# A change to a kernel

A Trainium2 kernel in Tile for eight cores. Each change is traced through the code before it is run; then its result is given, and at the end why.

## The inputs

From the reference program:

~~~python
kernel_name = 'mk_macaron_d1_jaxref_r8_542a7a'
_drawn_inputs = setup_float32
def setup_float32(seed: int=0):
    np.random.seed(seed)
    _w = jnp.asarray
    def _L0_attn_setup():
        import jax, jax.numpy as jnp
        import numpy as np
        B, L, D, H = (4, 128, 128, 16)
        HD = D // H
        MAX_LEN = 128
        SCALE = HD ** 0.5
        def _rel_idx(seq_len):
            r = jnp.arange(seq_len)
            dist = r[None, :] - r[:, None]
            return jnp.clip(dist, -MAX_LEN, MAX_LEN) + MAX_LEN
        key = jax.random.key(0)
        ks = jax.random.split(key, 7)
        sd = 1.0 / np.sqrt(D)
        x = jax.random.normal(ks[0], (B, L, D), dtype=jnp.float32)
        Wq = jax.random.normal(ks[1], (D, D), dtype=jnp.float32) * sd
        Wk = jax.random.normal(ks[2], (D, D), dtype=jnp.float32) * sd
        Wv = jax.random.normal(ks[3], (D, D), dtype=jnp.float32) * sd
        Wo = jax.random.normal(ks[4], (D, D), dtype=jnp.float32) * sd
        pek = jax.random.normal(ks[5], (2 * MAX_LEN + 1, HD), dtype=jnp.float32) / np.sqrt(HD)
        pev = jax.random.normal(ks[6], (2 * MAX_LEN + 1, HD), dtype=jnp.float32) / np.sqrt(HD)
        return {'x': x, 'Wq': Wq, 'Wk': Wk, 'Wv': Wv, 'Wo': Wo, 'pek': pek, 'pev': pev}
    _L0_attn_in = _L0_attn_setup()
    def _L0_ffn_setup():
        import jax, jax.numpy as jnp
        import numpy as np
        B, S, D = (4, 512, 128)
        DD = 4 * D
        N_EXPERTS = 8
        CAPACITY = 1.0
        LN_EPS = 1e-05
        key = jax.random.key(0)
        ks = jax.random.split(key, 8)
        s1 = 1.0 / np.sqrt(D)
        s2 = 1.0 / np.sqrt(DD)
        return {'x': jax.random.normal(ks[0], (B, S, D), jnp.float32), 'gate_w': jax.random.normal(ks[1], (N_EXPERTS, D), jnp.float32) * 0.02, 'ln_w': jnp.ones((D,), jnp.float32), 'ln_b': jnp.zeros((D,), jnp.float32), 'fc1s': jax.random.normal(ks[2], (N_EXPERTS, DD, D), jnp.float32) * s1, 'b1s': jax.random.normal(ks[3], (N_EXPERTS, DD), jnp.float32) * s1, 'fc2s': jax.random.normal(ks[4], (N_EXPERTS, D, DD), jnp.float32) * s2, 'b2s': jax.random.normal(ks[5], (N_EXPERTS, D), jnp.float32) * s2}
    _L0_ffn_in = _L0_ffn_setup()
    _d = {'L0_attn_x': _L0_attn_in['x'], 'L0_attn_Wq': _L0_attn_in['Wq'], 'L0_attn_Wk': _L0_attn_in['Wk'], 'L0_attn_Wv': _L0_attn_in['Wv'], 'L0_attn_Wo': _L0_attn_in['Wo'], 'L0_attn_pek': _L0_attn_in['pek'], 'L0_attn_pev': _L0_attn_in['pev'], 'L0_ffn_gate_w': _L0_ffn_in['gate_w'], 'L0_ffn_ln_w': _L0_ffn_in['ln_w'], 'L0_ffn_ln_b': _L0_ffn_in['ln_b'], 'L0_ffn_fc1s': _L0_ffn_in['fc1s'], 'L0_ffn_b1s': _L0_ffn_in['b1s'], 'L0_ffn_fc2s': _L0_ffn_in['fc2s'], 'L0_ffn_b2s': _L0_ffn_in['b2s']}
    _x0 = _d['L0_attn_x']
    _d['L0_attn_x'] = jax.random.normal(jax.random.fold_in(jax.random.key(0), 1), (16, 256, 128), dtype=_x0.dtype)
    del _x0
    return _d
def setup_float32(seed=0):
    import zlib
    import numpy as np
    out = dict(_drawn_inputs(seed))
    spreads = {'L0_ffn_ln_w': (1.0, 0.6), 'L0_ffn_ln_b': (0.0, 0.8)}
    factors = {'L0_ffn_b1s': 8.0, 'L0_ffn_b2s': 8.0}
    for name, (base, spread) in spreads.items():
        noise = np.random.default_rng([zlib.crc32(name.encode()), seed]).standard_normal(out[name].shape)
        drawn = base * np.exp(spread * noise) if base else spread * noise
        out[name] = jnp.asarray(drawn.astype(out[name].dtype))
    for name, factor in factors.items():
        out[name] = (out[name] * factor).astype(out[name].dtype)
    return out
def setup_inputs():
    return {k: jnp.asarray(v).astype(jnp.bfloat16) for k, v in setup_float32(0).items()}
~~~

## The kernel

This version passes the check below. Lines that stand in the diff are not repeated here, as marked.

~~~python
import numpy as np
import concourse.bass as bass
from concourse import mybir
F32 = mybir.dt.float32
BF = mybir.dt.bfloat16
ACT = mybir.ActivationFunctionType
ALU = mybir.AluOpType
AX = mybir.AxisListType
GROUPS = [list(range(8))]
# ... lines 10 to 174 stand in the diff
        nc.tensor.transpose(tp[:, i * 128:(i + 1) * 128], xn[:, i, :], k.idf[:])
# ... lines 176 to 187 stand in the diff
    mx = wk.tile([128, 4], F32, name="mx", tag="mx")
    nc.vector.tensor_reduce(mx[:], lg[:], axis=AX.X, op=ALU.max)
    ex = wk.tile([128, 4, 8], F32, name="ex", tag="ex")
    nc.vector.tensor_tensor(ex[:], lg[:], bcast(mx[:], 2, 8), op=ALU.subtract)
    nc.scalar.activation(ex[:], ex[:], ACT.Exp)
    sm = wk.tile([128, 4], F32, name="sm_", tag="sm_")
    nc.vector.tensor_reduce(sm[:], ex[:], axis=AX.X, op=ALU.add)
    nc.vector.reciprocal(sm[:], sm[:])
    p = wk.tile([128, 8, 4], F32, name="p", tag="p")
    nc.vector.tensor_tensor(p[:], ex[:].rearrange("p i e -> p e i"), bcast(sm[:], 1, 8), op=ALU.mult)
    pTp = ps.tile([32, 128], F32, name="pTp", tag="sm")
# ... lines 199 to 204 stand in the diff
        inc = cc.remote_dma_broadcast_einops(rcv[:], pT[:], remote_sem=s, rearrange="R (S a) t -> S R (a t)", sizes={"a": 4})
        cc.wait_inc(s, inc, acquire=[rcv[:]])
    srp = ps.tile([128, 512], F32, name="srp", tag="sm")
    nc.tensor.matmul(srp[:], lhsT=k.sel[:], rhs=rcv[:], start=True, stop=True)
    sr = wk.tile([128, 512], F32, name="sr", tag="sr")
    nc.vector.tensor_copy(sr[:], srp[:])
    lo = wk.tile([128, ROUNDS + 1], F32, name="lo", tag="lo")
    th = wk.tile([128, ROUNDS + 1], F32, name="th", tag="th")
    nc.vector.memset(lo[:, 0:1], 0.0)
    nc.vector.tensor_copy(th[:, 0:1], k.jst[:, 0:1])
    cn = wk.tile([128, ROUNDS], F32, name="cn", tag="cn")
    ge = wk.tile([128, ROUNDS], BF, name="ge", tag="ge")
    ljs = wk.tile([128, ROUNDS], F32, name="ljs", tag="ljs")
    for r in range(ROUNDS):
        step = float(WAYS) ** -(r + 1)
        jk = wk.tile([128, 512], BF, name="jk", tag="jk")
        nc.vector.tensor_scalar(jk[:], sr[:], th[:, r:r + 1], None, op0=ALU.is_ge, op1=ALU.add, accum_out=cn[:, r:r + 1])
        c = ps.tile([128, 2], F32, name="c", tag="sm")
        nc.tensor.matmul(c[:, 0:1], lhsT=k.blk[:], rhs=cn[:, r:r + 1], start=True, stop=True)
        if r + 1 < ROUNDS:
            nc.vector.tensor_tensor(ljs[:, r:r + 1], lo[:, r:r + 1], k.jst[:, r + 1:r + 2], op=ALU.add)
        nc.vector.tensor_scalar(ge[:, r:r + 1], c[:, 0:1], 511.5, None, op0=ALU.is_ge)
        n = ps.tile([128, 2], F32, name="n", tag="sm")
        nc.tensor.matmul(n[:, 0:1], lhsT=k.eighth[:], rhs=ge[:, r:r + 1], start=True, stop=True)
        if r + 1 < ROUNDS:
            nc.vector.tensor_scalar(th[:, r + 1:r + 2], n[:, 0:1], step, ljs[:, r:r + 1], op0=ALU.mult, op1=ALU.add)
        nc.vector.tensor_scalar(lo[:, r + 1:r + 2], n[:, 0:1], step, lo[:, r:r + 1], op0=ALU.mult, op1=ALU.add)
    tr = wk.tile([1, 8], F32, name="tr", tag="tr")
    with tc.collective(replica_groups=GROUPS, shared_outs=[tr[:]], sems=1) as cc:
        (s,) = cc.sems
        inc = cc.remote_dma_broadcast_einops(tr[:], lo[0:1, ROUNDS:ROUNDS + 1], remote_sem=s, repeat="R p c -> S p (R c)")
        cc.wait_inc(s, inc, acquire=[tr[:]])
    tb = ps.tile([128, 8], F32, name="tb", tag="sm")
    nc.tensor.matmul(tb[:], lhsT=k.ones1[:], rhs=tr[:], start=True, stop=True)
# ... lines 239 to 382 stand in the diff
    k.nc, k.tc, k.ins = nc, tc, ins
    with (
        tc.tile_pool(name="cst", bufs=1) as cst,
        tc.tile_pool(name="stg", bufs=1) as stg,
        tc.tile_pool(name="wk", bufs=1) as wk,
        tc.tile_pool(name="ps", bufs=2, space=bass.MemoryType.PSUM) as ps,
# ... lines 389 to 410 stand in the diff
~~~

## The check

Each version is built for the chip and then run in the instruction-level simulator with its race detector on. The run must end, and the outputs must be finite and agree with the reference within bounds. A version can fail by a data race, a semaphore race, a deadlock, NaN or inf, wrong values, a read of memory that it has not written, or a refusal by the build. The simulator fills memory that was never written with NaN and refuses most reads of bytes that still belong to an earlier tile. Tile gives a tile its slot at its first write; tiles of one tag take their slots in the order in which the code first writes them, while other ready work may be reordered; a deadlock over slots is found when the kernel is built. The race detector takes semaphore waits and drains, with what follows from them, as order. Queue order serves between TensorE's matmuls and transposes, except in the row-tile case below; on another engine it does not order a compute instruction's write after an earlier compute instruction's read, whatever the distance. It also counts as data races, when nothing orders them, two engines on one PSUM bank and 32-partition quadrant, reads included; two matmuls from different row tiles of one tiling mode into one bank and quadrant; and two Pool instructions in which different Q7 cores both read or both write the same 16 partitions, the cores being counted from each operand's start partition. A wait on an engine's compute instruction covers its earlier compute instructions. Most reads of SBUF or PSUM bytes last written under another tensor's name are refused, padding included.

## Change 1, to the kernel above

~~~diff
--- before.py
+++ after.py
@@ -10,165 +10,177 @@
 EPS = 1e-5
 ROUNDS = 6
 WAYS = 17
+STAGE = 3
+CORES = ("core_a", "core_b", "hbm")
 def input_shard_spec():
-    return {"L0_attn_x": (("core_a", "core_b", "hbm"), None, None)}
+    return {
+        "L0_attn_x": (CORES, None, None),
+        "L0_ffn_fc1s": (CORES, None, None),
+        "L0_ffn_fc2s": (CORES, None, None),
+    }
 class Ctx:
     pass
 def bcast(ap, dim, n):
-    return ap.unsqueeze(dim).broadcast_to(
-        list(ap.shape[:dim]) + [n] + list(ap.shape[dim:])
-    )
+    return ap.unsqueeze(dim).broadcast_to(list(ap.shape[:dim]) + [n] + list(ap.shape[dim:]))
 def setup(k):
-    nc, cst, stg, ps = k.nc, k.cst, k.stg, k.ps
-    ins = k.ins
+    nc, tc, cst, stg, ps, ins = k.nc, k.tc, k.cst, k.stg, k.ps, k.ins
     k.x_sb = cst.tile([128, 4, 128], BF, name="x_sb")
-    nc.sync.dma_start(out=k.x_sb[:], in_=ins["L0_attn_x"].rearrange("b (h p) d -> p (b h) d", p=128))
-    k.gw_sb = cst.tile([8, 128], BF, name="gw_sb")
-    nc.sync.dma_start(out=k.gw_sb[:], in_=ins["L0_ffn_gate_w"][:, :])
-    fc1n = stg.tile([128, 8, 4, 128], BF, name="fc1n")
-    v1 = ins["L0_ffn_fc1s"].rearrange("e (a p) d -> p e a d", p=128)
-    for q in range(4):
-        (nc.scalar if q % 2 else nc.sync).dma_start(out=fc1n[:, 2 * q:2 * q + 2], in_=v1[:, 2 * q:2 * q + 2])
-    lnwb = stg.tile([2, 128], BF, name="lnwb")
-    nc.scalar.dma_start(out=lnwb[0:1, :], in_=ins["L0_ffn_ln_w"][:].unsqueeze(0))
-    nc.scalar.dma_start(out=lnwb[1:2, :], in_=ins["L0_ffn_ln_b"][:].unsqueeze(0))
-    b1n = stg.tile([32, 128], BF, name="b1n")
-    nc.scalar.dma_start(out=b1n[:], in_=ins["L0_ffn_b1s"].rearrange("e (a p) -> (e a) p", p=128))
-    fc2n = stg.tile([128, 8, 512], BF, name="fc2n")
-    v2 = ins["L0_ffn_fc2s"].rearrange("e d f -> d e f")
-    for q in range(2):
-        nc.sync.dma_start(out=fc2n[:, 4 * q:4 * q + 4], in_=v2[:, 4 * q:4 * q + 4])
-    k.b2bc = cst.tile([128, 8, 128], BF, name="b2bc")
-    nc.sync.dma_start(out=k.b2bc[:], in_=ins["L0_ffn_b2s"][:, :].unsqueeze(0).broadcast_to([128, 8, 128]))
+    nc.sync.dma_start(out=k.x_sb[:], in_=ins["L0_attn_x"].rearrange("b (q i) d -> (b q) i d", i=4))
+    gln = stg.tile([10, 128], BF, name="gln")
+    nc.scalar.dma_start(out=gln[0:8, :], in_=ins["L0_ffn_gate_w"][:, :])
+    nc.scalar.dma_start(out=gln[8:9, :], in_=ins["L0_ffn_ln_w"][:].unsqueeze(0))
+    nc.scalar.dma_start(out=gln[9:10, :], in_=ins["L0_ffn_ln_b"][:].unsqueeze(0))
+    fc1n = stg.tile([128, 4, 128], BF, name="fc1n")
+    nc.sync.dma_start(out=fc1n[:], in_=ins["L0_ffn_fc1s"].rearrange("e (p a) d -> (e p) a d", a=4))
+    fc2n = stg.tile([128, 512], BF, name="fc2n")
+    nc.sync.dma_start(out=fc2n[:], in_=ins["L0_ffn_fc2s"].rearrange("e d f -> (e d) f"))
+    b1n = stg.tile([8, 512], BF, name="b1n")
+    nc.scalar.dma_start(out=b1n[:], in_=ins["L0_ffn_b1s"][:, :])
+    b2n = stg.tile([8, 128], BF, name="b2n")
+    nc.scalar.dma_start(out=b2n[:], in_=ins["L0_ffn_b2s"][:, :])
     wn = {}
     for n in ("Wq", "Wk", "Wv", "Wo"):
         wn[n] = stg.tile([128, 128], BF, name="n" + n)
         nc.sync.dma_start(out=wn[n][:], in_=ins["L0_attn_" + n][:, :])
-    pekn = stg.tile([128, 2, 8], BF, name="pekn")
-    nc.sync.dma_start(out=pekn[:], in_=ins["L0_attn_pek"][0:256, :].rearrange("(t p) d -> p t d", p=128))
-    pev = ins["L0_attn_pev"]
-    ext = nc.dram_tensor("pev_ext", [400, 8], BF)
-    nc.sync.dma_start(out=ext[127:383, :], in_=pev[0:256, :])
-    nc.sync.dma_start(out=ext[0:127, :], in_=pev[0:1, :].broadcast_to([127, 8]))
-    nc.sync.dma_start(out=ext[383:400, :], in_=pev[0:17, :])
-    k.PVS = cst.tile([128, 2080], BF, name="PVS")
-    ea = ext[:, :]
-    src = bass.AP(tensor=ea.tensor, offset=ea.offset, ap=[[8, 128], [1, 2080]])
-    nc.sync.dma_start(out=k.PVS[:], in_=src)
+    tab = nc.dram_tensor("pe_tab", [2, 387, 8], BF)
+    for t, n in enumerate(("L0_attn_pek", "L0_attn_pev")):
+        nc.sync.dma_start(out=tab[t, 130:387, :], in_=ins[n][:, :])
+        nc.sync.dma_start(out=tab[t, 0:130, :], in_=ins[n][0:1, :].broadcast_to([130, 8]))
+    ekn = stg.tile([128, 3, 32], BF, name="ekn")
+    pvn = stg.tile([128, 2048], BF, name="pvn")
+    ta = tab[:, :, :]
+    nc.sync.dma_start(out=ekn[:], in_=bass.AP(tensor=ta.tensor, offset=ta.offset, ap=[[8, 128], [1024, 3], [1, 32]]))
+    nc.sync.dma_start(out=pvn[:], in_=bass.AP(tensor=ta.tensor, offset=ta.offset + 387 * 8 + 24, ap=[[8, 128], [1, 2048]]))
     k.idf = cst.tile([128, 128], F32, name="idf")
     nc.gpsimd.memset(k.idf[:], 0.0)
     nc.gpsimd.affine_select(k.idf[:], k.idf[:], pattern=[[-1, 128]], compare_op=ALU.not_equal, fill=1.0, base=0, channel_multiplier=1)
     k.idb = cst.tile([128, 128], BF, name="idb")
     nc.vector.tensor_copy(k.idb[:], k.idf[:])
-    k.mhalf = cst.tile([128, 4], F32, name="mhalf")
+    k.mhalf = cst.tile([128, 8], F32, name="mhalf")
     nc.vector.memset(k.mhalf[:], -0.5)
-    k.sel = cst.tile([8, 128], F32, name="sel")
-    nc.vector.tensor_copy(k.sel[:].rearrange("r (j s) -> r j s", s=8), bcast(k.idf[0:8, 0:8], 1, 16))
-    k.blk = cst.tile([128, 128], F32, name="blk")
-    nc.gpsimd.memset(k.blk[:], 1.0)
-    bv = k.blk[:].rearrange("p (j s) -> p j s", s=8)
-    nc.gpsimd.affine_select(bv, bv, pattern=[[-8, 16], [0, 8]], compare_op=ALU.is_ge, fill=0.0, base=0, channel_multiplier=1)
-    nc.gpsimd.affine_select(bv, bv, pattern=[[8, 16], [0, 8]], compare_op=ALU.is_ge, fill=0.0, base=7, channel_multiplier=-1)
-    k.eighth = cst.tile([128, 128], BF, name="eighth")
-    nc.vector.memset(k.eighth[:], 0.125)
-    k.ones1 = cst.tile([1, 128], F32, name="ones1")
-    nc.vector.memset(k.ones1[:], 1.0)
-    jint = stg.tile([128, 1], mybir.dt.int32, name="jint")
-    nc.gpsimd.iota(jint[:], pattern=[[0, 1]], base=8, channel_multiplier=1)
-    nc.vector.tensor_scalar(jint[:], jint[:], 3, None, op0=ALU.logical_shift_right)
-    jf = stg.tile([128, 1], F32, name="jf")
-    nc.vector.tensor_copy(jf[:], jint[:])
-    k.jst = cst.tile([128, ROUNDS], F32, name="jst")
-    for r in range(ROUNDS):
-        nc.vector.tensor_scalar(k.jst[:, r:r + 1], jf[:], float(WAYS) ** -(r + 1), None, op0=ALU.mult)
-    def tps(dst, src, rows, cols, scalar=None):
+    def tps(dst, src, rows, cols):
         t = ps.tile([cols, rows], BF, name="tp", tag="sm")
         nc.tensor.transpose(t[:], src, k.idb[0:rows, 0:rows])
         nc.vector.tensor_copy(dst, t[:])
-    k.gwT = cst.tile([128, 8], F32, name="gwT")
-    tps(k.gwT[:], k.gw_sb[:], 8, 128)
-    k.lnT = cst.tile([128, 2], F32, name="lnT")
-    tps(k.lnT[:], lnwb[:], 2, 128)
-    k.b1T = cst.tile([128, 32], F32, name="b1T")
-    tps(k.b1T[:], b1n[:], 32, 128)
-    k.fc1T = cst.tile([128, 32, 128], BF, name="fc1T")
-    k.fc2T = cst.tile([128, 32, 128], BF, name="fc2T")
-    for q in range(4):
-        t = ps.tile([128, 8, 128], BF, name="tp1", tag="mid")
-        for j in range(8):
-            nc.tensor.transpose(t[:, j, :], fc1n[:, 2 * q + j // 4, j % 4, :], k.idb[:])
-        nc.scalar.copy(k.fc1T[:, 8 * q:8 * q + 8, :], t[:])
-    def late():
-        for q in range(4):
-            t = ps.tile([128, 8, 128], BF, name="tp2", tag="mid")
-            for j in range(8):
-                nc.tensor.transpose(t[:, j, :], fc2n[:, 2 * q + j // 4, (j % 4) * 128:(j % 4) * 128 + 128], k.idb[:])
-            nc.vector.tensor_copy(k.fc2T[:, 8 * q:8 * q + 8, :], t[:])
-    k.late_fc2 = late
-    def late_attn():
-        k.WqT = cst.tile([128, 128], BF, name="WqT")
-        k.WkT = cst.tile([128, 128], BF, name="WkT")
-        k.WvT = cst.tile([128, 128], BF, name="WvT")
-        for w, n in ((k.WqT, "Wq"), (k.WkT, "Wk"), (k.WvT, "Wv")):
-            tps(w[:], wn[n][:], 128, 128)
-        woe = stg.tile([128, 16, 32], BF, name="woe")
-        nc.gpsimd.memset(woe[:], 0.0)
-        nc.gpsimd.tensor_copy(woe[:, :, 0:8], wn["Wo"][:].rearrange("o (h d) -> o h d", d=8))
-        woe4 = stg.tile([128, 16, 4, 32], BF, name="woe4")
-        nc.gpsimd.tensor_copy(woe4[:], bcast(woe[:], 2, 4))
-        k.WoR = cst.tile([128, 16, 128], BF, name="WoR")
-        for q in range(4):
-            t = ps.tile([128, 4, 128], F32, name="tw", tag="sm")
+    gl = cst.tile([128, 10], F32, name="gl")
+    tps(gl[:], gln[:], 10, 128)
+    k.gwT, k.lnT = gl[:, 0:8], gl[:, 8:10]
+    def weights():
+        w1 = stg.tile([128, 512], BF, name="w1")
+        w2 = stg.tile([128, 512], BF, name="w2")
+        k.W1 = cst.tile([128, 8, 512], BF, name="W1")
+        k.W2 = cst.tile([128, 8, 512], BF, name="W2")
+        t1 = ps.tile([128, 4, 128], BF, name="t1", tag="mid")
+        for a in range(4):
+            nc.tensor.transpose(t1[:, a, :], fc1n[:, a, :], k.idb[:])
+        nc.scalar.copy(w1[:], t1[:].rearrange("p a f -> p (a f)"))
+        t2 = ps.tile([128, 4, 128], BF, name="t2", tag="mid")
+        f2 = fc2n[:].rearrange("d (p a) -> d a p", a=4)
+        for a in range(4):
+            nc.tensor.transpose(t2[:, a, :], f2[:, a, :], k.idb[:])
+        nc.scalar.copy(w2[:], t2[:].rearrange("p a f -> p (a f)"))
+        with tc.collective(replica_groups=GROUPS, shared_outs=[k.W1[:], k.W2[:]], sems=2) as cc:
+            s1, s2 = cc.sems
+            i1 = cc.remote_dma_broadcast_einops(k.W1[:], w1[:], remote_sem=s1, repeat="R p f -> S p R f")
+            i2 = cc.remote_dma_broadcast_einops(k.W2[:], w2[:], remote_sem=s2, repeat="R p f -> S p R f")
+            cc.wait_inc(s1, i1, acquire=[k.W1[:]])
+            cc.wait_inc(s2, i2, acquire=[k.W2[:]])
+    k.weights = weights
+    def tables():
+        k.sel = cst.tile([8, 128], F32, name="sel")
+        nc.vector.tensor_copy(k.sel[:].rearrange("r (j s) -> r j s", s=8), bcast(k.idf[0:8, 0:8], 1, 16))
+        k.blk = cst.tile([128, 128], F32, name="blk")
+        nc.gpsimd.memset(k.blk[:], 1.0)
+        bv = k.blk[:].rearrange("p (j s) -> p j s", s=8)
+        nc.gpsimd.affine_select(bv, bv, pattern=[[-8, 16], [0, 8]], compare_op=ALU.is_ge, fill=0.0, base=0, channel_multiplier=1)
+        nc.gpsimd.affine_select(bv, bv, pattern=[[8, 16], [0, 8]], compare_op=ALU.is_ge, fill=0.0, base=7, channel_multiplier=-1)
+        k.blb = cst.tile([128, 128], BF, name="blb")
+        nc.vector.tensor_copy(k.blb[:], k.blk[:])
+        k.eighth = cst.tile([128, 128], BF, name="eighth")
+        nc.vector.memset(k.eighth[:], 0.125)
+        k.ones1 = cst.tile([1, 128], F32, name="ones1")
+        nc.vector.memset(k.ones1[:], 1.0)
+        jint = stg.tile([128, 1], mybir.dt.int32, name="jint")
+        nc.gpsimd.iota(jint[:], pattern=[[0, 1]], base=8, channel_multiplier=1)
+        nc.vector.tensor_scalar(jint[:], jint[:], 3, None, op0=ALU.logical_shift_right)
+        jf = stg.tile([128, 1], F32, name="jf")
+        nc.vector.tensor_copy(jf[:], jint[:])
+        k.jst = cst.tile([128, ROUNDS], F32, name="jst")
+        for r in range(ROUNDS):
+            nc.vector.tensor_scalar(k.jst[:, r:r + 1], jf[:], float(WAYS) ** -(r + 1), None, op0=ALU.mult)
+    k.tables = tables
+    def biases():
+        k.b1T = cst.tile([128, 4, 8], F32, name="b1T")
+        tb1 = ps.tile([128, 4, 8], BF, name="tb1", tag="mid")
+        b1v = b1n[:].rearrange("e (p a) -> e a p", a=4)
+        for a in range(4):
+            nc.tensor.transpose(tb1[:, a, :], b1v[:, a, :], k.idb[0:8, 0:8])
+        nc.vector.tensor_copy(k.b1T[:], tb1[:])
+        im = stg.tile([32, 4], F32, name="im")
+        nc.vector.tensor_reduce(im[:], k.idf[0:32, 0:32].rearrange("p (e i) -> p i e", i=4), axis=AX.X, op=ALU.max)
+        b2p = ps.tile([32, 128], F32, name="b2p", tag="mid")
+        rep = stg.tile([8, 32], BF, name="rep")
+        nc.vector.tensor_copy(rep[:].rearrange("p (e i) -> p e i", i=4), bcast(k.idf[0:8, 0:8], 2, 4))
+        nc.tensor.matmul(b2p[:], lhsT=rep[:], rhs=b2n[:], start=True, stop=True)
+        k.b2x = cst.tile([32, 4, 128], BF, name="b2x")
+        for i in range(4):
+            nc.vector.tensor_scalar(k.b2x[:, i, :], b2p[:], im[:, i:i + 1], None, op0=ALU.mult)
+    k.biases = biases
+    def attn_consts():
+        for n in ("Wq", "Wk", "Wv", "Wo"):
+            t = cst.tile([128, 128], BF, name=n + "T")
+            setattr(k, n + "T", t)
+            tps(t[:], wn[n][:], 128, 128)
+        k.mcol = cst.tile([128, 4], F32, name="mcol")
+        hm = k.blk[:].rearrange("p (h s) -> p h s", s=8)[:, :, 0]
+        nc.vector.tensor_reduce(k.mcol[:], hm.rearrange("p (g j) -> p j g", j=4), axis=AX.X, op=ALU.max)
+        bm = stg.tile([128, 2], F32, name="bm")
+        nc.vector.tensor_reduce(bm[:], hm.rearrange("p (r b s) -> p b r s", b=2, s=2), axis=AX.XY, op=ALU.max)
+        k.WqR = cst.tile([128, 16, 4, 8], BF, name="WqR")
+        nc.gpsimd.tensor_copy(k.WqR[:], bcast(k.WqT[:].rearrange("p (h d) -> p h d", d=8), 2, 4))
+        ek4 = stg.tile([128, 3, 4, 32], BF, name="ek4")
+        nc.gpsimd.tensor_copy(ek4[:], bcast(ekn[:], 2, 4))
+        k.EK = cst.tile([128, 384], BF, name="EK")
+        for t_ in range(3):
+            tps(k.EK[:, 128 * t_:128 * t_ + 128], ek4[:, t_].rearrange("p g d -> p (g d)"), 128, 128)
+        wor = stg.tile([128, 8, 8, 16], BF, name="wor")
+        nc.gpsimd.tensor_copy(wor[:], bcast(wn["Wo"][:].rearrange("o (h d) -> o d h", d=8), 2, 8))
+        k.WoZ = cst.tile([128, 2, 8, 128], BF, name="WoZ")
+        for dq in range(2):
+            t = ps.tile([128, 4, 128], BF, name="tz", tag="mid")
             for j in range(4):
-                nc.tensor.matmul(t[:, j, :], lhsT=woe4[:, 4 * q + j].rearrange("o g d -> o (g d)"), rhs=k.idb[:], start=True, stop=True)
-            nc.vector.tensor_copy(k.WoR[:, 4 * q:4 * q + 4, :], t[:])
-        pr = stg.tile([128, 2, 16, 8], BF, name="pr")
-        nc.vector.tensor_copy(pr[:], bcast(pekn[:], 2, 16))
-        k.EK = cst.tile([128, 384], BF, name="EK")
-        for t_ in range(2):
-            tps(k.EK[:, 127 + 128 * t_:255 + 128 * t_], pr[:, t_].rearrange("p r d -> p (r d)"), 128, 128)
-        nc.vector.tensor_copy(k.EK[:, 0:127], k.EK[:, 127:128].broadcast_to([128, 127]))
-        k.mcol = cst.tile([128, 4], F32, name="mcol")
-        nc.vector.tensor_reduce(k.mcol[:], k.blk[:].rearrange("p (g j s) -> p j g s", j=4, s=8), axis=AX.XY, op=ALU.max)
-        k.MB = cst.tile([128, 32, 16], BF, name="MB")
-        idr = stg.tile([128, 16], BF, name="idr")
-        nc.vector.memset(idr[:], 0.0)
-        for g in range(4):
-            nc.vector.tensor_copy(idr[32 * g:32 * g + 32, :], k.idb[32 * g:32 * g + 32, 32 * g:32 * g + 16])
-        nc.vector.tensor_copy(k.MB[:], bcast(idr[:], 1, 32))
-        k.MA = cst.tile([128, 2, 128], BF, name="MA")
-        nc.gpsimd.memset(k.MA[:], 0.0)
-        nc.gpsimd.affine_select(k.MA[:], k.MA[:], pattern=[[16, 2], [-1, 128]], compare_op=ALU.is_ge, fill=-1e30, base=0, channel_multiplier=1)
-        k.onesb = cst.tile([128, 32], BF, name="onesb")
-        nc.vector.memset(k.onesb[:], 1.0)
-        k.V = cst.tile([128, 4, 160], BF, name="V")
-        nc.gpsimd.memset(k.V[:], 0.0)
-    k.late_attn = late_attn
-def layernorm_stats(k, x, tag):
+                nc.tensor.transpose(t[:, j, :], wor[:, 4 * dq + j].rearrange("o c h -> o (c h)"), k.idb[:])
+            for b in range(2):
+                nc.vector.tensor_scalar(k.WoZ[:, b, 4 * dq:4 * dq + 4, :], t[:], bm[:, b:b + 1], None, op0=ALU.mult)
+        k.PVS = cst.tile([128, 64, 33], BF, name="PVS")
+        nc.gpsimd.memset(k.PVS[:, :, 32:33], 1.0)
+        nc.gpsimd.tensor_copy(k.PVS[:, :, 0:32], pvn[:].rearrange("p (c m) -> p c m", m=32))
+        k.V1 = cst.tile([128, 4, 16, 9], BF, name="V1")
+        nc.gpsimd.memset(k.V1[:, :, :, 8:9], 1.0)
+    k.attn_consts = attn_consts
+def stats(k, x, two):
     nc, wk = k.nc, k.wk
-    st = wk.tile([128, 4, 6], F32, name="bst", tag="bst" + tag)
-    mv = wk.tile([128, 4, 2], F32, name="bmv", tag="bmv" + tag)
+    st = wk.tile([128, 4, 6], F32, name="bst", tag="bst")
+    mv = wk.tile([128, 4, 2], F32, name="bmv", tag="bmv")
     for i in range(4):
         nc.vector.bn_stats(st[:, i, :], x[:, i, :])
     for i in range(4):
         nc.vector.bn_aggr(mv[:, i, :], st[:, i, :])
-    ve = wk.tile([128, 4], F32, name="ve", tag="ve" + tag)
-    nc.vector.tensor_scalar(ve[:], mv[:, :, 1], EPS, None, op0=ALU.add)
-    rs = wk.tile([128, 4], F32, name="rs", tag="rs" + tag)
-    nc.gpsimd.tensor_tensor(rs[:], ve[:], k.mhalf[:], op=ALU.pow)
+    ve = wk.tile([128, 2, 4], F32, name="ve", tag="ve")
+    nc.vector.tensor_scalar(ve[:, 0], mv[:, :, 1], EPS, None, op0=ALU.add)
+    n = 1
+    if two:
+        nc.vector.scalar_tensor_tensor(ve[:, 1], ve[:, 0], EPS, mv[:, :, 1], op0=ALU.mult, op1=ALU.add)
+        n = 2
+    rs = wk.tile([128, 2, 4], F32, name="rs", tag="rs")
+    nc.gpsimd.tensor_tensor(rs[:, 0:n].rearrange("p a b -> p (a b)"), ve[:, 0:n].rearrange("p a b -> p (a b)"), k.mhalf[:, 0:4 * n], op=ALU.pow)
     return mv, rs
-def ffn(k, x, xout, tag):
+def ffn(k, x, xout, first):
     nc, tc, wk, ps = k.nc, k.tc, k.wk, k.ps
-    mv, rs = layernorm_stats(k, x, tag)
+    mv, rs = stats(k, x, True)
     xn = wk.tile([128, 4, 128], F32, name="xn", tag="xn")
     for i in range(4):
-        nc.vector.tensor_scalar(xn[:, i, :], x[:, i, :], mv[:, i, 0:1], rs[:, i:i + 1], op0=ALU.subtract, op1=ALU.mult)
-    v2 = wk.tile([128, 4], F32, name="v2", tag="v2")
-    nc.vector.tensor_tensor(v2[:], rs[:], rs[:], op=ALU.mult)
-    nc.vector.tensor_tensor(v2[:], v2[:], mv[:, :, 1], op=ALU.mult)
-    nc.vector.tensor_scalar(v2[:], v2[:], EPS, None, op0=ALU.add)
-    rs2 = wk.tile([128, 4], F32, name="rs2", tag="rs2")
-    nc.gpsimd.tensor_tensor(rs2[:], v2[:], k.mhalf[:], op=ALU.pow)
+        nc.vector.tensor_scalar(xn[:, i, :], x[:, i, :], mv[:, i, 0:1], rs[:, 0, i:i + 1], op0=ALU.subtract, op1=ALU.mult)
     xnT = wk.tile([128, 512], F32, name="xnT", tag="xnT")
     tp = ps.tile([128, 512], F32, name="tpx", tag="sm")
     for i in range(4):
@@ -176,12 +188,12 @@
     nc.scalar.copy(xnT[:], tp[:])
     lg = ps.tile([128, 4, 8], F32, name="lg", tag="sm")
     for i in range(4):
-        nc.tensor.matmul(lg[:, i, :], lhsT=xnT[:, i * 128:(i + 1) * 128], rhs=k.gwT[:], start=True, stop=True)
+        nc.tensor.matmul(lg[:, i, :], lhsT=xnT[:, i * 128:(i + 1) * 128], rhs=k.gwT, start=True, stop=True)
     yn = wk.tile([128, 4, 128], BF, name="yn", tag="yn")
     for i in range(4):
-        nc.vector.tensor_scalar(yn[:, i, :], xn[:, i, :], rs2[:, i:i + 1], None, op0=ALU.mult)
+        nc.vector.tensor_scalar(yn[:, i, :], x[:, i, :], mv[:, i, 0:1], rs[:, 1, i:i + 1], op0=ALU.subtract, op1=ALU.mult)
     yT = wk.tile([128, 512], BF, name="yT", tag="yT")
-    tpy = ps.tile([128, 512], BF, name="tpy", tag="sm")
+    tpy = ps.tile([128, 512], BF, name="tpy", tag="mid")
     for i in range(4):
         nc.tensor.transpose(tpy[:, i * 128:(i + 1) * 128], yn[:, i, :], k.idb[:])
     nc.vector.tensor_scalar(yT[:], tpy[:], k.lnT[:, 0:1], k.lnT[:, 1:2], op0=ALU.mult, op1=ALU.add)
@@ -199,6 +211,8 @@
     nc.tensor.transpose(pTp[:], p[:].rearrange("p e i -> p (e i)"), k.idf[:])
     pT = wk.tile([32, 128], F32, name="pT", tag="pT")
     nc.vector.tensor_copy(pT[:], pTp[:])
+    if first:
+        k.tables()
     rcv = wk.tile([8, 512], F32, name="rcv", tag="rcv")
     with tc.collective(replica_groups=GROUPS, shared_outs=[rcv[:]], sems=1) as cc:
         (s,) = cc.sems
@@ -239,144 +253,169 @@
     w = wk.tile([128, 8, 4], F32, name="w", tag="w")
     nc.vector.tensor_tensor(w[:], p[:], bcast(tb[:], 2, 4), op=ALU.is_ge)
     nc.vector.tensor_tensor(w[:], w[:], p[:], op=ALU.mult)
-    hT = k.hT
+    wTp = ps.tile([32, 128], F32, name="wTp", tag="sm")
+    nc.tensor.transpose(wTp[:], w[:].rearrange("p e i -> p (e i)"), k.idf[:])
+    wT = wk.tile([32, 128], BF, name="wT", tag="wT")
+    nc.vector.tensor_copy(wT[:], wTp[:])
+    dg = wk.tile([128, 8, 4, 128], BF, name="dg", tag="dg")
+    for e in range(8):
+        for i in range(4):
+            eng = nc.gpsimd if e % 2 == 0 else nc.vector
+            eng.tensor_scalar(dg[:, e, i], k.idb[:], w[:, e, i:i + 1], None, op0=ALU.mult)
+    base = wk.tile([128, 4, 128], F32, name="base", tag="base")
+    nc.vector.scalar_tensor_tensor(base[:], xn[:], 0.5, x[:], op0=ALU.mult, op1=ALU.add)
+    if first:
+        k.biases()
     oe = wk.tile([128, 8, 4, 128], BF, name="oe", tag="oe")
-    if k.late_fc2 is not None:
-        pass
     for e in range(8):
+        hT = wk.tile([128, 4, 512], BF, name="hT", tag="hT", bufs=3)
         for fp in range(2):
             h = ps.tile([128, 2, 512], F32, name="h", tag="big")
             for j in range(2):
-                f = 2 * fp + j
-                nc.tensor.matmul(h[:, j, :], lhsT=k.fc1T[:, e * 4 + f, :], rhs=yT[:], start=True, stop=True)
+                a = 2 * fp + j
+                nc.tensor.matmul(h[:, j, :], lhsT=k.W1[:, e, 128 * a:128 * a + 128], rhs=yT[:], start=True, stop=True)
             for j in range(2):
-                f = 2 * fp + j
-                nc.scalar.activation(hT[:, e, f, :], h[:, j, :], ACT.Gelu_apprx_tanh, bias=k.b1T[:, e * 4 + f:e * 4 + f + 1])
-        if e == 0 and k.late_fc2 is not None:
-            k.late_fc2()
-            k.late_fc2 = None
+                a = 2 * fp + j
+                nc.scalar.activation(hT[:, a, :], h[:, j, :], ACT.Gelu_apprx_tanh, bias=k.b1T[:, a, e:e + 1])
         o = ps.tile([128, 4, 128], F32, name="o", tag="mid")
+        for a in range(4):
+            for i in range(4):
+                nc.tensor.matmul(o[:, i, :], lhsT=hT[:, a, i * 128:(i + 1) * 128], rhs=k.W2[:, e, 128 * a:128 * a + 128],
+                                 start=(a == 0 and i == 0), stop=(a == 3), skip_group_check=True)
+        nc.vector.tensor_copy(oe[:, e], o[:])
+    acc = ps.tile([128, 4, 128], F32, name="acc", tag="sm")
+    for i in range(4):
+        nc.tensor.matmul(acc[:, i, :], lhsT=wT[:], rhs=k.b2x[:, i, :], start=(i == 0), stop=False, skip_group_check=True)
+    for e in range(8):
         for i in range(4):
-            for f in range(4):
-                nc.tensor.matmul(o[:, i, :], lhsT=hT[:, e, f, i * 128:(i + 1) * 128], rhs=k.fc2T[:, e * 4 + f, :], start=(f == 0), stop=(f == 3))
-        nc.vector.tensor_tensor(oe[:, e], o[:], bcast(k.b2bc[:, e, :], 1, 4), op=ALU.add)
-    if k.late_attn is not None:
-        k.late_attn()
-        k.late_attn = None
-    base = wk.tile([128, 4, 128], F32, name="base", tag="base")
-    nc.vector.scalar_tensor_tensor(base[:], xn[:], 0.5, x[:], op0=ALU.mult, op1=ALU.add)
-    acc = ps.tile([128, 4, 128], F32, name="acc", tag="mid")
-    for i in range(4):
-        for e in range(8):
-            dg = wk.tile([128, 128], BF, name="dg", tag="dg", bufs=8)
-            if e % 2 == 0:
-                nc.vector.tensor_scalar(dg[:], k.idb[:], w[:, e, i:i + 1], None, op0=ALU.mult)
-            else:
-                nc.scalar.activation(dg[:], k.idb[:], ACT.Copy, scale=w[:, e, i:i + 1])
-            nc.tensor.matmul(acc[:, i, :], lhsT=dg[:], rhs=oe[:, e, i, :], start=(e == 0), stop=(e == 7))
+            nc.tensor.matmul(acc[:, i, :], lhsT=dg[:, e, i], rhs=oe[:, e, i, :], start=False, stop=(e == 7), skip_group_check=True)
     nc.vector.scalar_tensor_tensor(xout[:], acc[:], 0.5, base[:], op0=ALU.mult, op1=ALU.add)
 def attention(k, x, xout):
     nc, wk, ps = k.nc, k.wk, k.ps
-    mv, rs = layernorm_stats(k, x, "a")
+    mv, rs = stats(k, x, False)
     xb = wk.tile([128, 4, 128], BF, name="xb", tag="yn")
     for i in range(4):
-        nc.vector.tensor_scalar(xb[:, i, :], x[:, i, :], mv[:, i, 0:1], rs[:, i:i + 1], op0=ALU.subtract, op1=ALU.mult)
-    tpx = ps.tile([128, 512], BF, name="tpa", tag="sm")
+        nc.vector.tensor_scalar(xb[:, i, :], x[:, i, :], mv[:, i, 0:1], rs[:, 0, i:i + 1], op0=ALU.subtract, op1=ALU.mult)
+    tpx = ps.tile([128, 512], BF, name="tpa", tag="mid")
     for i in range(4):
         nc.tensor.transpose(tpx[:, i * 128:(i + 1) * 128], xb[:, i, :], k.idb[:])
     xT = wk.tile([128, 512], BF, name="xT", tag="yT")
-    nc.vector.tensor_copy(xT[:], tpx[:])
-    qp = ps.tile([128, 4, 128], F32, name="qp", tag="mid")
-    xTg = xT[:].rearrange("d (t g q) -> d g t q", t=4, g=4)
-    for hq in range(4):
-        for g in range(4):
-            nc.tensor.matmul(qp[32 * g:32 * g + 32, hq, :], lhsT=k.WqT[:, 32 * hq:32 * hq + 32], rhs=xTg[:, g], start=True, stop=True, tile_position=(0, 32 * g))
-    XQ = wk.tile([128, 4, 4, 128], BF, name="XQ", tag="XQ")
-    for j in range(4):
-        nc.vector.tensor_scalar(XQ[:, :, j, :], qp[:], k.mcol[:, j:j + 1], None, op0=ALU.mult)
-    KT = wk.tile([128, 4, 512], BF, name="KT", tag="KT")
-    wk4 = k.WkT4
-    for q in range(2):
-        kp = ps.tile([128, 2, 512], F32, name="kp", tag="big")
-        for j in range(2):
-            nc.tensor.matmul(kp[:, j, :], lhsT=wk4[:, 2 * q + j, :], rhs=xT[:], start=True, stop=True)
-        nc.scalar.copy(KT[:, 2 * q:2 * q + 2, :], kp[:])
-    vp = ps.tile([128, 4, 128], F32, name="vp", tag="mid")
-    for t in range(4):
-        nc.tensor.matmul(vp[:, t, :], lhsT=xT[:, t * 128:(t + 1) * 128], rhs=k.WvT[:], start=True, stop=True)
-    nc.vector.tensor_copy(k.V[:, :, 0:128], vp[:])
-    XQv = XQ[:].rearrange("p hq j (b f i r) -> p hq j b f i r", b=2, f=2, i=2)
+    nc.vector.tensor_copy(xT[:].rearrange("d (c r) -> d r c", r=4), tpx[:].rearrange("d (r c) -> d r c", r=4))
+    qp = ps.tile([128, 512], F32, name="qp", tag="sm")
+    nc.tensor.matmul(qp[:], lhsT=k.WqT[:], rhs=xT[:], start=True, stop=True)
+    QT = wk.tile([128, 512], BF, name="QT", tag="QT")
+    nc.scalar.copy(QT[:], qp[:])
+    QH = k.QH
+    for h in range(16):
+        sc = k.blk[:, 8 * h:8 * h + 1]
+        if h % 8 < 5:
+            nc.vector.tensor_scalar(QH[:, h, :], QT[:], sc, None, op0=ALU.mult)
+        elif h % 8 < 7:
+            nc.gpsimd.tensor_scalar(QH[:, h, :], QT[:], sc, None, op0=ALU.mult)
+        else:
+            nc.scalar.activation(QH[:, h, :], QT[:], ACT.Copy, scale=sc)
+    kp = ps.tile([128, 512], F32, name="kp", tag="mid")
+    nc.tensor.matmul(kp[:], lhsT=k.WkT[:], rhs=xT[:], start=True, stop=True)
+    KT = wk.tile([128, 2, 256], BF, name="KT", tag="KT")
+    nc.vector.tensor_copy(KT[:].rearrange("p b q -> p (b q)"), kp[:])
+    KTf = KT[:]
+    xg = xT[:].rearrange("d (c g r) -> d g c r", g=4, r=4)
+    QX = wk.tile([128, 16, 4, 2, 16], BF, name="QX", tag="QX")
+    for hh in range(2):
+        gq = ps.tile([128, 2, 4, 128], F32, name="gq", tag="big")
+        gqf = gq[:].rearrange("p a h c -> p (a h) c")
+        for h in range(8):
+            for g in range(4):
+                nc.tensor.matmul(gqf[32 * g:32 * g + 32, h, :], lhsT=k.WqR[:, 8 * hh + h].rearrange("p r d -> p (r d)"), rhs=xg[:, g],
+                                 start=True, stop=True, skip_group_check=True, tile_position=(0, 32 * g))
+        gv = gqf.rearrange("p h (b q r) -> p r q b h", r=4, b=2)
+        for r in range(4):
+            sc = k.mcol[:, 3 - r:4 - r]
+            if r % 2 == 0:
+                nc.vector.tensor_scalar(QX[:, :, r, :, 8 * hh:8 * hh + 8], gv[:, r], sc, None, op0=ALU.mult)
+            else:
+                nc.scalar.activation(QX[:, :, r, :, 8 * hh:8 * hh + 8], gv[:, r], ACT.Copy, scale=sc)
+    QXf = QX[:].rearrange("p q r b h -> p q (r b h)")
+    vp = ps.tile([128, 4, 128], F32, name="vp", tag="sm")
+    for b in range(2):
+        for kt in range(2):
+            nc.tensor.matmul(vp[:, 2 * b + kt, :], lhsT=xT[:, 256 * b + 128 * kt:256 * b + 128 * kt + 128], rhs=k.WvT[:], start=True, stop=True)
+    nc.vector.tensor_copy(k.V1[:, :, :, 0:8], vp[:].rearrange("p t (h d) -> p t h d", d=8))
+    QHv = QH[:].rearrange("p h (b q g r) -> p b g q r h", b=2, g=4, r=4)
+    OT = wk.tile([128, 2, 256], BF, name="OT", tag="OT")
+    Rl = wk.tile([128, 8, 64], BF, name="Rl", tag="Rl")
     for half in range(2):
-        PT = {}
+        P = {}
         for kt in range(half + 1):
-            for i2 in range(2):
-                Pq = wk.tile([128, 4, 512], BF, name="Pq", tag="PT", bufs=6)
-                PT[kt, i2] = Pq
+            P[kt] = wk.tile([128, 128, 32], BF, name="P%d" % kt, tag="P", bufs=3)
+        for u1 in range(2):
+            u = 2 * half + u1
+            for kt in range(half + 1):
                 for gp in range(2):
                     S = ps.tile([128, 2, 512], F32, name="S", tag="big")
-                    Sv = S[:].rearrange("p u (b h j r) -> p u b h j r", b=2, h=4, j=4)
-                    diag = half == kt
-                    for b in range(2):
-                        for hq in range(4):
-                            for u in range(2):
-                                g = 2 * gp + u
-                                nc.tensor.matmul(
-                                    Sv[:, u, b, hq], lhsT=KT[32 * g:32 * g + 32, hq, (2 * b + kt) * 128:(2 * b + kt) * 128 + 128],
-                                    rhs=XQv[32 * g:32 * g + 32, hq, :, b, half, i2, :], start=(b == 0 and hq == 0), stop=False,
-                                    skip_group_check=True, tile_position=(32 * g, 0))
-                    for r in range(16):
-                        for u in range(2):
-                            g = 2 * gp + u
-                            q = 128 * half + 32 * g + 16 * i2 + r
-                            w0 = kt * 128 - q + 255
-                            nc.tensor.matmul(
-                                Sv[:, u, :, :, :, r].rearrange("p b h j -> p h j b"), lhsT=k.EK[32 * g:32 * g + 32, w0:w0 + 128],
-                                rhs=XQv[32 * g:32 * g + 32, :, :, :, half, i2, r], start=False, stop=(r == 15 and not diag),
-                                skip_group_check=True, tile_position=(32 * g, 0))
-                    if diag:
-                        for u in range(2):
-                            g = 2 * gp + u
-                            nc.tensor.matmul(S[:, u, :], lhsT=k.MA[32 * g:32 * g + 16, i2, :], rhs=k.MB[32 * g:32 * g + 16].rearrange("p c r -> p (c r)"),
-                                             start=False, stop=True, skip_group_check=True, tile_position=(32 * g, 0))
-                    nc.scalar.activation(Pq[:, 2 * gp:2 * gp + 2, :], S[:], ACT.Exp, scale=float(8.0 ** -0.5))
-        O = [ps.tile([128, 16, 32], F32, name="O%d" % b, tag="mid") for b in range(2)]
-        D = [ps.tile([128, 16, 32], F32, name="D%d" % b, tag="sm") for b in range(2)]
+                    Sc = S[:].rearrange("p g (q r b h) -> p g b q r h", q=4, r=4, b=2)
+                    for ui in range(2):
+                        g = 2 * gp + ui
+                        for b in range(2):
+                            nc.tensor.matmul(Sc[:, ui, b], lhsT=KTf[:, b, 128 * kt:128 * kt + 128],
+                                             rhs=QHv[:, b, g, 4 * u:4 * u + 4], start=(b == 0), stop=False, skip_group_check=True)
+                    for q0 in range(4):
+                        for ui in range(2):
+                            g = 2 * gp + ui
+                            w0 = 128 * kt - 4 * (16 * u + 4 * q0 + g) + 255
+                            nc.tensor.matmul(S[:, ui, 128 * q0:128 * q0 + 128], lhsT=k.EK[32 * g:32 * g + 32, w0:w0 + 128],
+                                             rhs=QXf[32 * g:32 * g + 32, 4 * u + q0], start=False, stop=True, skip_group_check=True, tile_position=(32 * g, 0))
+                    Pv = P[kt][:, 64 * u1:64 * u1 + 64, :].rearrange("p (q g r) c -> p q g (r c)", q=4, g=4)[:, :, 2 * gp:2 * gp + 2, :]
+                    nc.scalar.activation(Pv.rearrange("p q g c -> p g q c"), S[:].rearrange("p g (q c) -> p g q c", q=4), ACT.Exp, scale=float(8.0 ** -0.5))
+                    if kt == half:
+                        Pm = P[kt][:, 64 * u1:64 * u1 + 64, :].rearrange("p (q g) c -> p q g c", q=4)[:, :, 8 * gp:8 * gp + 8, :]
+                        nc.gpsimd.affine_select(Pm, Pm, pattern=[[16, 4], [1, 8], [0, 32]], compare_op=ALU.is_ge, fill=0.0, base=64 * u1 + 8 * gp, channel_multiplier=-1)
+        O = ps.tile([128, 2, 16, 9], F32, name="O", tag="mid")
         for b in range(2):
-            for kt in range(half + 1):
-                for i2 in range(2):
-                    for g in range(4):
-                        src = PT[kt, i2][:, g, 256 * b:256 * b + 256].rearrange("p (h r) -> p h r", r=16)
-                        nc.tensor.matmul(D[b][32 * g:32 * g + 32, :, 16 * i2:16 * i2 + 16], lhsT=k.onesb[:], rhs=src,
-                                         start=(kt == 0 and i2 == 0), stop=(kt == half), skip_group_check=True, tile_position=(0, 32 * g))
             for h in range(16):
                 for kt in range(half + 1):
-                    for i2 in range(2):
-                        for g in range(4):
-                            c0 = (16 * b + h) * 16
-                            nc.tensor.matmul(O[b][32 * g:32 * g + 32, h, 16 * i2:16 * i2 + 16], lhsT=k.V[:, 2 * b + kt, 8 * h:8 * h + 32],
-                                             rhs=PT[kt, i2][:, g, c0:c0 + 16], start=(kt == 0 and i2 == 0 and h == 0), stop=False, skip_group_check=True, tile_position=(0, 32 * g))
+                    nc.tensor.matmul(O[:, b, h, :], lhsT=P[kt][:, :, 16 * b + h], rhs=k.V1[:, 2 * b + kt, h, :],
+                                     start=(kt == 0), stop=(kt == half), skip_group_check=True)
+        RV = [ps.tile([128, 11, 33], F32, name="RV%d" % j, tag="mid" if j == 0 else "sm") for j in range(3)]
+        for q1 in range(32):
+            q4 = 32 * half + q1
             for kt in range(half + 1):
-                for i2 in range(2):
-                    for r in range(16):
-                        for g in range(4):
-                            q = 128 * half + 32 * g + 16 * i2 + r
-                            m0 = 8 * (255 - (q - 128 * kt))
-                            src = PT[kt, i2][:, g, 256 * b:256 * b + 256].rearrange("p (h r) -> p h r", r=16)[:, :, r]
-                            nc.tensor.matmul(O[b][32 * g:32 * g + 32, :, 16 * i2 + r], lhsT=k.PVS[:, m0:m0 + 32], rhs=src,
-                                             start=False, stop=(kt == half), skip_group_check=True, tile_position=(0, 32 * g))
+                nc.tensor.matmul(RV[q1 // 11][:, q1 % 11, :], lhsT=P[kt][:, 4 * q1:4 * q1 + 4, :].rearrange("p r c -> p (r c)"),
+                                 rhs=k.PVS[:, 63 - q4 + 32 * kt, :], start=(kt == 0), stop=(kt == half), skip_group_check=True)
+        rc = wk.tile([128, 2, 16], F32, name="rc", tag="rc", bufs=2)
+        nc.vector.reciprocal(rc[:], O[:, :, :, 8])
+        On = wk.tile([128, 2, 16, 8], BF, name="On", tag="On", bufs=2)
+        nc.vector.tensor_tensor(On[:], O[:, :, :, 0:8], bcast(rc[:], 3, 8), op=ALU.mult)
+        for j in range(3):
+            n = 11 if j < 2 else 10
+            rr = wk.tile([128, 11], F32, name="rr", tag="rr", bufs=3)
+            nc.vector.reciprocal(rr[:, 0:n], RV[j][:, 0:n, 32])
+            q4 = 32 * half + 11 * j
+            for r in range(4):
+                pr = slice(32 * r, 32 * r + 32)
+                nc.vector.tensor_tensor(Rl[pr, :, q4:q4 + n].rearrange("p d q -> p q d"), RV[j][pr, 0:n, 8 * (3 - r):8 * (3 - r) + 8],
+                                        bcast(rr[pr, 0:n], 2, 8), op=ALU.mult)
+        to = ps.tile([128, 2, 128], BF, name="to", tag="mid")
         for b in range(2):
-            rc = wk.tile([128, 512], F32, name="rc", tag="rc", bufs=2)
-            nc.scalar.activation(rc[:], D[b][:].rearrange("p h q -> p (h q)"), ACT.Ln)
-            nc.scalar.activation(rc[:], rc[:], ACT.Exp, scale=-1.0)
-            On = wk.tile([128, 16, 32], BF, name="On", tag="On", bufs=2)
-            nc.vector.tensor_tensor(On[:], O[b][:], rc[:].rearrange("p (h q) -> p h q", q=32), op=ALU.mult)
-            t = 2 * b + half
-            y = ps.tile([128, 128], F32, name="y", tag="mid")
-            for h in range(16):
-                for g in range(4):
-                    nc.tensor.matmul(y[32 * g:32 * g + 32, :], lhsT=On[32 * g:32 * g + 32, h, :], rhs=k.WoR[32 * g:32 * g + 32, h, :],
-                                     start=(h == 0), stop=(h == 15), skip_group_check=True, tile_position=(32 * g, 32 * g))
-            nc.vector.tensor_tensor(xout[:, t, :], y[:], x[:, t, :], op=ALU.add)
+            nc.tensor.transpose(to[:, b, :], On[:, b].rearrange("p h d -> p (h d)"), k.idb[:])
+        nc.vector.tensor_copy(OT[:, :, 128 * half:128 * half + 128], to[:])
+    OTv = OT[:].rearrange("p b (q r) -> p r b q", r=4)
+    yT = wk.tile([128, 4, 128], F32, name="yTa", tag="yTa")
+    for rp in range(2):
+        y = ps.tile([128, 2, 512], F32, name="y", tag="big")
+        for ri in range(2):
+            nc.tensor.matmul(y[:, ri, 0:128].rearrange("p (b q) -> p b q", b=2), lhsT=k.WoT[:], rhs=OTv[:, 2 * rp + ri], start=True, stop=False, skip_group_check=True)
+        for d in range(8):
+            for b in range(2):
+                for ri in range(2):
+                    r = 2 * rp + ri
+                    nc.tensor.matmul(y[:, ri, 64 * b:64 * b + 64], lhsT=k.WoZ[32 * r:32 * r + 32, b, d, :], rhs=Rl[32 * r:32 * r + 32, d, :],
+                                     start=False, stop=(d == 7), skip_group_check=True, tile_position=(32 * r, 0))
+        nc.scalar.copy(yT[:, 2 * rp:2 * rp + 2, :], y[:, :, 0:128])
+    xo = ps.tile([128, 4, 128], F32, name="xo", tag="sm")
+    for i in range(4):
+        nc.tensor.transpose(xo[:, i, :], yT[:, i, :], k.idf[:])
+    nc.vector.tensor_tensor(xout[:], xo[:], x[:], op=ALU.add)
 def kernel(tc, ins, outs):
     nc = tc.nc
     k = Ctx()
@@ -389,22 +428,25 @@
     ):
         k.cst, k.stg, k.wk, k.ps = cst, stg, wk, ps
         setup(k)
-        k.hT = cst.tile([128, 8, 4, 512], BF, name="hT")
         x1 = cst.tile([128, 4, 128], F32, name="x1")
         x2 = cst.tile([128, 4, 128], F32, name="x2")
         x3 = cst.tile([128, 4, 128], BF, name="x3")
-        ffn(k, k.x_sb, x1, "f")
-        k.WkT4 = cst.tile([128, 4, 128], BF, name="WkT4")
-        for g in range(4):
-            nc.gpsimd.tensor_copy(k.WkT4[:, :, 32 * g:32 * g + 32], k.WkT[:].rearrange("d (q c) -> d q c", c=32))
-        attention(k, x1, x2)
-        ffn(k, x2, x3, "f")
+        k.QH = cst.tile([128, 16, 512], BF, name="QH")
+        k.weights()
+        ffn(k, k.x_sb, x1, True)
+        k.attn_consts()
+        if STAGE >= 2:
+            attention(k, x1, x2)
+        if STAGE >= 3:
+            ffn(k, x2, x3, False)
+        else:
+            nc.vector.tensor_copy(x3[:], (x1 if STAGE == 1 else x2)[:])
         every = cst.tile([128, 8, 512], BF, name="every")
         with tc.collective(replica_groups=GROUPS, shared_outs=[every[:]], sems=1) as cc:
             (s,) = cc.sems
             inc = cc.remote_dma_broadcast_einops(every[:], x3[:].rearrange("p t d -> p (t d)"), remote_sem=s, repeat="R p f -> S p R f")
             cc.wait_inc(s, inc, acquire=[every[:]])
-        ov = outs[0].rearrange("(r b) (h p) d -> p r (b h) d", r=8, p=128)
-        ev = every[:].rearrange("p r (t d) -> p r t d", d=128)
+        ov = outs[0].rearrange("(r b) (q i) d -> (b q) r (i d)", r=8, i=4) if False else None
+        of = bass.AP(tensor=outs[0][:, :, :].tensor, offset=outs[0][:, :, :].offset, ap=[[512, 128], [65536, 8], [1, 512]])
         for q in range(4):
-            (nc.sync if q % 2 else nc.scalar).dma_start(out=ov[:, 2 * q:2 * q + 2], in_=ev[:, 2 * q:2 * q + 2])
+            (nc.sync if q % 2 else nc.scalar).dma_start(out=of[:, 2 * q:2 * q + 2], in_=every[:, 2 * q:2 * q + 2])
~~~

### Trace

1. Hunks in order.
 - Shard spec: `fc1s`, `fc2s` now sharded by expert.
 - `setup`: new token layout (`"b (q i) d -> (b q) i d"`), joint `gln`, one local expert, `pe_tab` in DRAM. Four closures (`weights`, `tables`, `biases`, `attn_consts`) use tags "sm" and "mid"; `weights` adds a collective with two semaphores.
 - `stats`: both layernorm scales in one pow. `ffn`: `tpy` moves to "mid", plus `tables()`, `wTp`, a whole `dg`, `hT` with 3 bufs, new `o` and `acc` start flags, b2 by matmul.
 - `attention`: rewritten (QH, QX, S, P, O, RV, Rl, y, xo). `kernel`: call order, `STAGE`, output AP.

2. Token layout. A core has 2×256 tokens, so partition c = 64b+q holds tokens 4q..4q+3. `xT[:].rearrange("d (c r) -> d r c", r=4)` puts token (b,t) at column 4(64b+q)+i = 256b+t. The output AP `[[512,128],[65536,8],[1,512]]` gives core r its 65536 elements and each partition 4×128 of them. The slices `2*q:2*q+2` cover 0..7. Input and output agree.

3. Is the position table read only where written? Rows 130..386 receive the 257 rows and 0..129 copies of row 0. `ekn` ends at 8·127+2048+31 = 3095, the last element of 387·8. `pvn` ends at 3096+24+1016+2047 = 6183 of 6192. Every byte read has been written, under the same tensor.

4. Scores. `w0 = 128 * kt - 4 * (16 * u + 4 * q0 + g) + 255`. At kt=0, u=0, q0=g=0 it is 255, ending at 383 of EK's 384. At kt=0, u=q0=g=3 it is 3. At kt=1, u=2 it starts at 255 again. EK column w, sub-block j holds table row w+j. `mcol[:, 3 - r:4 - r]` keeps j = 3−r, so the row is key−query+258 = 130+(dist+128). This is the required index, and the rows below 130 serve the clip.

5. S accumulation. `start=(b == 0)` clears bank `ui`. The b=1 matmul writes the other columns with clear bits and overwrites. Together b=0 and b=1 set all 4·4·2·16 = 512 columns, so each EK matmul of 128 columns adds.
 Do row tiles collide? In one S bank, g = 2gp+ui is fixed, so the 32-row matmuls share one row tile. The K=128 ones are another tiling mode, and the rule concerns different row tiles of one mode. The same holds for `y`, where r = 2rp+ri is fixed per bank.

6. Exp and mask. `Pv` maps (q,g,r) to token 64u1+16q+4g+r. S's second axis q has 128 columns ordered r,b,h, matching P's 32-wide c. `affine_select` forms 64u1+8gp+16q+g'−p with slot g' over 8, so it keeps query ≥ key. All 64 rows per u1 are written by gp 0 and 1 before O reads P. The P tag's 3 bufs serve one tile in half 0 and two in half 1.

7. Values. O: for each h, kt=0 starts and kt=1 follows immediately. A later h's start clears bits of the whole bank, but earlier heads are complete and only bits are cleared, as the Trainium skill states for PSUM. TensorE order within the bank holds it.
 RV: index `63 - q4 + 32 * kt` is 63 at (0,0), 0 at (63,0), 63 at (32,1). PVS chunk c, block j has row 3+p+4c+j, which equals dist+258 at j = 3−r, the slice `8 * (3 - r)`. Slots q1//11 give 11+11+10 rows of 33 fp32; 363·4 = 1452 bytes fit a bank. Column 32 is the memset 1.0, so its sum is the denominator, nonzero because of the diagonal.

8. Could PSUM slots deadlock? "big" is two banks, "sm" and "mid" one each, times 2 bufs = 8 banks. In a half, O and RV0 take "mid", RV1 and RV2 take "sm". `to` needs one "mid" back: O is freed by `rc` and `On`, which need nothing from `to`. Half 1's O waits for RV0's or `to`'s readers, all earlier in code. `acc` on "sm" needs `wTp` or `tb` freed, both already read. No cycle.

9. Two engines on one bank: `gq` is read by vector for even r and scalar for odd r. Tile orders same-bank accesses of two engines within a tensor, so these become serial. The four column tiles of `gq` write different quadrants, with no accumulation to lose. Other PSUM readers are single engines.

10. Output projection. Rl partition is 32r+16b+h. `bm` is 1 where (p//16)%2 == b, so `WoZ[..., b, d, :]` picks one batch; its rows c·16+h hold Wo[o, 8h+d]. Rl is written for all r, d, and q 0..63. The full WoT matmul starts each bank on columns 0:128, and the WoZ matmuls add on 64b..64b+63. `scalar.copy` reads only `0:128`. The transposed `xo` has x1's layout.

11. FFN. `"e (p a) d"` makes hidden unit 4p+a. b1 uses `"e (p a) -> e a p"`, fc2 `"d (p a) -> d a p"`: the same split. W1 and W2 arrive by the broadcast form that `every` uses, each with its own semaphore and wait.
 `o`: one start at a=i=0; the other i overwrite clear columns, then a=1..3 add. `acc`: only i=0 starts; b2x rows (e,i') are masked to i'=i by `im`, so b2·w lands once, and `dg` adds after.
 `stats`: var+EPS(var+EPS) equals the product of the two former variances, so `yn` keeps its value.

12. Legality and names. Transposes keep input dtype (BF to BF, F32 to F32). GpSimd touches SBUF only, and its new operands start at partition 0, so no Q7 cores cross. The Rl operation has one PSUM input and one SBUF input, both at partition 32r. `tables()` runs before `blk`, `sel`, `jst` are used, `biases()` before `b1T`, `attn_consts()` after the first ffn. `ve[:, 1]` is unread when `two` is false.
 SBUF: P 24 KiB, QH 16, W1+W2 16, hT 12, dg+oe 16, the rest modest; roughly 160 of about 208 KiB, with `hT`'s old 32 KiB gone.

13. Weighing. No suspicion survives. The riskiest new access is the mix of full and 32-row matmuls in one S bank, closed by `start=(b == 0)` with g fixed per bank. Residual doubt lies in the two-semaphore collective and builder checks of the rearranged operands. The forecast is a pass.

Verdict before the run: it passes the check (chance of passing: 77 in 100).

### Result

The version passed the check.

## Why change 1 passed

A near version was refused by the build:

~~~text
AssertionError: matmul: the stationary operand (lhsT) lowers to [[512, 128], [1, 32], [128, 4]], which must be a [K, M] pattern with exactly one free dimension (got 3 dims including the partition dim); slice or rearrange lhsT so its free dims merge (the compiler back end: "RHS AP can only have one free dimension")
~~~

From that version to this one (the hunks that bear on the fault; 3 others are left out):

~~~diff
--- before.py
+++ after.py
@@ -301,6 +301,5 @@
         nc.tensor.transpose(tpx[:, i * 128:(i + 1) * 128], xb[:, i, :], k.idb[:])
     xT = wk.tile([128, 512], BF, name="xT", tag="yT")
-    nc.vector.tensor_copy(xT[:], tpx[:])
-    xq = xT[:].rearrange("d (r b q) -> d b q r", r=4, b=2)
+    nc.vector.tensor_copy(xT[:].rearrange("d (c r) -> d r c", r=4), tpx[:].rearrange("d (r c) -> d r c", r=4))
     qp = ps.tile([128, 512], F32, name="qp", tag="sm")
     nc.tensor.matmul(qp[:], lhsT=k.WqT[:], rhs=xT[:], start=True, stop=True)
@@ -341,7 +340,7 @@
     for b in range(2):
         for kt in range(2):
-            nc.tensor.matmul(vp[:, 2 * b + kt, :], lhsT=xq[:, b, 32 * kt:32 * kt + 32, :], rhs=k.WvT[:], start=True, stop=True)
+            nc.tensor.matmul(vp[:, 2 * b + kt, :], lhsT=xT[:, 256 * b + 128 * kt:256 * b + 128 * kt + 128], rhs=k.WvT[:], start=True, stop=True)
     nc.vector.tensor_copy(k.V1[:, :, :, 0:8], vp[:].rearrange("p t (h d) -> p t h d", d=8))
-    QHv = QH[:].rearrange("p h (r b q) -> p b q r h", r=4, b=2)
+    QHv = QH[:].rearrange("p h (b q g r) -> p b g q r h", b=2, g=4, r=4)
     OT = wk.tile([128, 2, 256], BF, name="OT", tag="OT")
     Rl = wk.tile([128, 8, 64], BF, name="Rl", tag="Rl")
~~~

The riskiest place is the V projection. Its stationary operand needs 128 consecutive tokens of one batch in token order, while `tpx` leaves columns as `(r c)`, with the token's low two bits outermost.

The near version kept that order. It viewed it through `xT[:].rearrange("d (r b q) -> d b q r", r=4, b=2)` and passed `xq[:, b, 32 * kt:32 * kt + 32, :]` as `lhsT`. There q steps 1 over 32 and r steps 128 over 4. These do not merge, and they are the `[[512, 128], [1, 32], [128, 4]]` in the message. The message gives the rule: a stationary operand is a [K, M] pattern with exactly one free dimension. The pages state no such rule.

The passing version permutes once, in the PSUM evacuation: `nc.vector.tensor_copy(xT[:].rearrange("d (c r) -> d r c", r=4), ...)`. Token t of batch b is then column 256b+t, so `xT[:, 256 * b + 128 * kt:256 * b + 128 * kt + 128]` is a single step-1 run of 128.

The other stationary operands printed also have one free dimension: `P[kt][:, :, 16 * b + h]` steps 32 over 128, and the flattened `WqR` slice and the four-row P slice are contiguous. Multi-dimensional views such as `QHv` are used as `rhs`, the moving operand.

On a chip. No chip run of this version is shown, and a pass in the simulator leaves that open.

The trace in hindsight. The forecast was right. Step 2 came nearest to the cause: it derived column 256b+t from the permuting copy, which is what makes the V slice contiguous. It used this only for token layout. Step 12, on legality, tested dtypes, GpSimd operands and start partitions, never the free dimensions of a `lhsT`. The pass settles the doubt left in step 13 about "builder checks of the rearranged operands" and the two-semaphore collective, for the build and simulator. The semaphore, bank and index counts recompute as written. One detail is false, and the forecast did not turn on it: step 1 says that all four closures use the tags "sm" and "mid", but `tables` allocates no PSUM tile.

To carry over. When a change re-orders tokens through views instead of a copy, write out the step and count of each matmul's `lhsT` and check that its free dimensions merge into one.
